# A change to a kernel

A Trainium2 kernel in raw Bass. Each change is traced through the code before it is run; then its result is given, and at the end why.

## The inputs

From the reference program:

~~~python
kernel_name = 'mk_seq_preln_d1_jaxref_r8_8492e7'
~~~

The reference program's inputs, by name, type and shape:

~~~text
L0_attn_x: float32 [2, 1024, 128]
L0_attn_h_filter: float32 [4, 128]
L0_attn_g_filter: float32 [4, 128]
L0_attn_h_synth: float32 [4, 128]
L0_attn_g_synth: float32 [4, 128]
L0_attn_norm_gamma: float32 [128]
L0_attn_norm_beta: float32 [128]
L0_ffn_gate_w: float32 [16, 128]
L0_ffn_up_w: float32 [16, 512, 128]
L0_ffn_up_b: float32 [16, 512]
L0_ffn_gw: float32 [16, 512, 128]
L0_ffn_gb: float32 [16, 512]
L0_ffn_down_w: float32 [16, 128, 512]
L0_ffn_down_b: float32 [16, 128]
L0_ffn_sh_gate_w: float32 [256, 128]
L0_ffn_sh_up_w: float32 [256, 128]
L0_ffn_sh_down_w: float32 [128, 256]
~~~

## The kernel

This version passes the check below. Parts that the changes do not touch are left out, as marked.

~~~python
from contextlib import ExitStack
import concourse.bass as bass
from concourse import mybir
ALU = mybir.AluOpType
ACT = mybir.ActivationFunctionType
AX = mybir.AxisListType
F32 = mybir.dt.float32
F16 = mybir.dt.float16
BF16 = mybir.dt.bfloat16
I32 = mybir.dt.int32
U32 = mybir.dt.uint32
U16 = mybir.dt.uint16
P = 128
LN_EPS = 1e-5
ATTN_EPS = 1e-6
HEAD = 8
def wavelet_attention_moe(nc, x, packed, weights, shared, down_b, out):
    NB, SEQ, C = x.shape
    TOK = NB * SEQ
    E, _, KINDS, FT, _ = weights.shape
    SHT = shared.shape[1] // KINDS
    CAP = -(-TOK * 2 // E)
    BLK = TOK // 256
    BPB = BLK // NB
    NT = TOK // P
    N1, N2 = SEQ // 2, SEQ // 4
    ROW = C + E
    GBUF = 6
    CH = CAP // P
    BITS = 30
    LOW = 14
    HI = 16
    h_rows = nc.dram_tensor("h_rows", [TOK, ROW], F32)
    ctx = ExitStack()
    with ctx:
        ctx.enter_context(nc.allow_low_precision(reason="exact integers"))
        def sb(name, shape, dt=F32):
            return ctx.enter_context(nc.sbuf_tensor(name, shape, dt))
        def sem(name):
            return ctx.enter_context(nc.semaphore(name))
        bank = [ctx.enter_context(nc.psum_tensor(f"bank{i}", [P, 512], F32)) for i in range(8)]
        ident = sb("ident", [P, P])
        same8 = sb("same8", [P, P])
        same8_bf = sb("same8_bf", [P, P], BF16)
        earlier = sb("earlier", [P, P], BF16)
# ... lines 46 to 49 left out
        consts = sb("consts", [P, packed.shape[1]])
        taps = consts[:, 0:16]
        gate_wT = consts[:, 16:32]
        biasT = consts[:, 32:160].rearrange("p (k j e) -> p k j e", k=2, j=FT)
        gamma_bc = consts[:, 160:160 + C]
        beta_bc = consts[:, 160 + C:160 + 2 * C]
        kvz = sb("kvz", [P, NB, C + C // HEAD])
        rden = sb("rden", [P, NB, N2 // P, C // HEAD])
        attn_tok = sb("attn_tok", [P, NB, N2 // P, C])
        comb = sb("comb", [P, 2, 3])
        diag = sb("diag", [P, 14, P])
        sh_wT = sb("sh_wT", [P, 6, P])
        x_tok = sb("x_tok", [P, NT, C])
        x1 = sb("x1", [P, NT, C])
        hrow = sb("hrow", [P, NT, ROW])
        hT = sb("hT", [P, NT, P])
        wT = sb("wT", [P, E, KINDS, FT, P])
        area = sb("area", [P, 2048 + 4 * 514 + 2 * 516 + 2 * 514 * 2 + 4 * 258])
        at = [0]
        def carve(n, base=None):
            if base is not None:
                at[0] = base
            a = area[:, at[0]:at[0] + n]
            at[0] += n
            return a
# ... lines 75 to 82 left out
        one_lo = carve(2048).bitcast(F16).rearrange("p (n b e) -> p n b e", b=HI, e=8)
        sel = carve(5 * 256).rearrange("p (k n) -> p k n", k=5)
        key = carve(3 * 128).bitcast(U16).rearrange("p (k n) -> p k n", k=3)
        bits = carve(512).bitcast(I32).rearrange("p (k n) -> p k n", k=2)
# ... lines 87 to 102 left out
        SGB = 1024 // CAP
        sgate_e = sgate[:, :, :].rearrange("p t n -> p (t n)").rearrange("p (s n) -> p s n", n=CAP)
        UP_BANKS = [bank[i] for i in (0, 1, 2, 6, 7)]
        def up_bank(q):
            return UP_BANKS[q % len(UP_BANKS)]
# ... lines 108 to 110 left out
        rstd = sb("rstd", [P, NT])
# ... lines 112 to 131 left out
        s_rstd = sem("s_rstd")
        s_const = sem("s_const")
        s_shift = sem("s_shift")
        s_pad = sem("s_pad")
        s_xnv = sem("s_xnv")
# ... lines 137 to 142 left out
        s_kT = sem("s_kT")
        s_attn = sem("s_attn")
        s_attnT = sem("s_attnT")
        s_apv = sem("s_apv")
        s_apa = sem("s_apa")
        s_up2h = sem("s_up2h")
        s_up2 = sem("s_up2")
        s_r1v = sem("s_r1v")
        s_r1a = sem("s_r1a")
        s_stats = sem("s_stats")
        s_aff = sem("s_aff")
        s_x1b = sem("s_x1b")
        s_hnv = sem("s_hnv")
        s_hna = sem("s_hna")
        s_xnT = sem("s_xnT")
        s_xp = sem("s_xp")
        s_l1 = sem("s_l1")
        s_l2 = sem("s_l2")
        s_exp = sem("s_exp")
        s_q = sem("s_q")
        s_qvT = sem("s_qvT")
        s_kv = sem("s_kv")
        s_kvm = sem("s_kvm")
        s_nd = sem("s_nd")
        s_up1 = sem("s_up1")
        s_t = sem("s_t")
        s_hTp = sem("s_hTp")
        s_hT = sem("s_hT")
        s_logit = sem("s_logit")
        s_score = sem("s_score")
        s_scT = sem("s_scT")
        s_hrow = sem("s_hrow")
# ... lines 175 to 211 left out
        PHASE = ((1, 0), (0, 1), (1, 1), (0, 2))
        TAPS = (((0, 0), (1, 1), (2, 2)), ((3, 1), (4, 2)))
        def tap_sum(f, k):
            return (taps[:, 8 + 4 * f:9 + 4 * f], comb[:, f, 2:3], taps[:, 11 + 4 * f:12 + 4 * f],
                    comb[:, f, 0:1], comb[:, f, 1:2])[k]
        NORMS = [("x", 0), ("x", 1), ("t", 0), ("t", 1), ("x1", 0), ("t", 2), ("x1", 1), ("t", 3), ("x1", 2), ("x1", 3)]
        def norm_no(kind, g):
            return NORMS.index((kind, g)) + 1
        def norm_tiles_of(n):
            kind, g = NORMS[n - 1]
            return tiles(g) if kind == "x" else group(g)
        LAST = NT // 4 - 1
        def group(g):
            return slice(4 * g, 4 * g + 4)
        def psum_t(i):
            return bank[i // 4][:, (i % 4) * P:(i % 4 + 1) * P]
        def tiles(b):
            return slice(b * NT // NB, (b + 1) * NT // NB)
        ROUNDS = [b for b in range(BITS - LOW - 2, -1, -2)] + [b for b in range(LOW - 2, -1, -2)]
        PERIOD = 5
        block = ctx.enter_context(nc.Block())
        @block.sync
        def _(sp):
            def load_x(b):
                sp.dma_start(x_tok[:, tiles(b), :].rearrange("p (k r) c -> p k (r c)", r=2),
                             x_v[:, b * BPB:(b + 1) * BPB, :]).then_inc(s_x[b], 16)
            load_x(0)
            sp.dma_start(consts[:, :], packed).then_inc(s_const, 16)
            load_x(1)
            sp.dma_start(sh_wT[:, :, :], shared).then_inc(s_shw, 16)
            for e in range(E):
                sp.dma_start(wT[:, e, :, :, :], weights[e]).then_inc(s_wT[e], 16)
            for b in range(NB):
                sp.wait_ge(s_hna, 2 * (b + 1))
                if b == NB - 1:
                    sp.wait_ge(s_hnv, 1)
                sp.wait_ge(s_hrow, 1)
                sp.dma_start(h_v[:, b * BPB:(b + 1) * BPB, :],
                             hrow[:, tiles(b), :].rearrange("p (k r) c -> p k (r c)", r=2)).then_inc(s_hstore, 16)
            sp.dma_start(down_b_bc[:, :, :].rearrange("p e c -> p (e c)"),
                         down_b.rearrange("e c -> (e c)").partition_broadcast(P)).then_inc(s_db_in, 16)
            for n in range(NT // 4):
                sp.wait_ge(s_base, n + 1)
                sp.dma_start(out_v[:, 2 * n:2 * n + 2, :],
                             x1[:, 4 * n:4 * n + 4, :].rearrange("p (k r) c -> p k (r c)", r=2)).then_inc(s_store, 16)
            sp.wait_ge(s_hstore, 16 * NB)
            sp.wait_ge(s_store, 16 * (NT // 4))
            sp.wait_ge(s_scat, 16 * CH * E)
        @block.gpsimd
        def _(pool):
            step = [0]
            def link(ins):
                step[0] += 1
                ins.then_inc(s_pool, 1)
                pool.wait_ge(s_pool, step[0])
            link(pool.memset(ident[:, :], 0.0))
            pool.affine_select(out=ident[:, :], in_=ident[:, :], compare_op=ALU.not_equal, fill=1.0, base=0,
                               pattern=[[-1, P]], channel_multiplier=1).then_inc(s_ident, 1)
            pool.memset(half_pow[:, :], -0.5)
# ... lines 271 to 289 left out
            link(pool.affine_select(out=sel_lo[:, :], in_=sel_lo[:, :], compare_op=ALU.is_ge, fill=0.0, base=7,
                                    pattern=[[-1, P]], channel_multiplier=8))
            pool.iota(token_no[:, :], pattern=[[1, 2], [256, BLK], [0, E]], base=0, channel_multiplier=2,
                      allow_small_or_imprecise_dtypes=True).then_inc(s_masks, 1)
            def norm_scale(n):
                w = norm_tiles_of(n)
                pool.wait_ge(s_stats, n)
                pool.tensor_tensor(rstd[:, w], var_eps[:, w], half_pow[:, w], ALU.pow).then_inc(s_rstd, 1)
            norm_scale(1)
            norm_scale(2)
            pool.wait_ge(s_const, 16)
            pool.wait_ge(s_xp, 4)
            acc, part = h1p[:, 1, 1:N1 + 1], sgate[:, 0, :]
            for k, (r, o) in enumerate(PHASE):
                dst = part if k else acc
                link(pool.tensor_tensor(dst, xp[:, r, 1, o:o + N1], taps[:, 4 + k:5 + k].to_broadcast([P, N1]), ALU.mult))
                if k:
                    ins = pool.tensor_tensor(acc, acc, part, ALU.add)
                    if k < 3:
                        link(ins)
            ins.then_inc(s_h1p, 1)
            pool.wait_ge(s_xnv, NB)
            pool.wait_ge(s_xna, NB)
            pool.tensor_tensor(x_tok[:, :, :], x_tok[:, :, :],
                               beta_bc.unsqueeze(1).to_broadcast([P, NT, C]), ALU.add).then_inc(s_xb, 1)
            for n in range(3, len(NORMS) + 1):
                norm_scale(n)
            def shared_add(n):
                pool.wait_ge(s_shdn, n + 1)
                x1_n = x1[:, group(n), :].rearrange("p i c -> p (i c)")
                pool.tensor_tensor(x1_n, sh_down[:, :], x1_n, ALU.add).then_inc(s_base, 1)
            pool.wait_ge(s_hna, LAST + 1)
            pool.wait_ge(s_hnv, 1)
            for n in range(LAST + 1):
                for t in range(SHT):
                    pool.wait_ge(s_shsil, SHT * n + t + 1)
                    pool.wait_ge(s_shupe, SHT * n + t + 1)
                    if n >= 2:
                        pool.wait_ge(s_shout, n - 1)
                    pool.tensor_tensor(sh_hid[:, n % 2, t, :], sh_up[:, t, :], sgate[:, t, :], ALU.mult).then_inc(s_shhid, 1)
                if n:
                    shared_add(n - 1)
            def gather(e):
                g, k = divmod(e, 8)
                if e % 8 == 0:
                    pool.wait_ge(s_rows, g + 1)
                if e >= GBUF:
                    pool.wait_ge(s_eo, CH * (e - GBUF + 1))
                for c in range(CH):
                    pool.indirect_dma_start(out=gath[:, e % GBUF, c, :], out_offset=None, in_=h_rows[:, :],
                                            in_offset=bass.IndirectOffsetOnAxis(ap=rows[:, g, c, k:k + 1], axis=0),
                                            ).then_inc(s_gath[e % GBUF], 16)
            def scatter(e):
                g, k = divmod(e, 8)
                if e == 0:
                    pool.wait_ge(s_store, 16 * (NT // 4))
                else:
                    pool.wait_ge(s_scat, 16 * CH * e)
                for c in range(CH):
                    pool.wait_ge(s_eo, CH * e + c + 1)
                    pool.indirect_dma_start(out=out_rows, in_=eo[:, e % 2, c, :], in_offset=None,
                                            out_offset=bass.IndirectOffsetOnAxis(ap=rows[:, g, c, k:k + 1], axis=0),
                                            compute_op=ALU.add).then_inc(s_scat, 16)
            pool.wait_ge(s_hstore, 16 * NB)
            for e in range(GBUF - 1):
                gather(e)
                if e == 3:
                    shared_add(LAST)
            for e in range(E):
                if e + GBUF - 1 < E:
                    gather(e + GBUF - 1)
                scatter(e)
        def weigh(act, e):
            act.wait_ge(s_eb, e + 1)
            for c in range(CH):
                act.activation(eo[:, e % 2, c, :], eo[:, e % 2, c, :], ACT.Copy,
                               scale=gath[:, e % GBUF, c, C + e:C + e + 1]).then_inc(s_eo, 1)
        @block.scalar
        def _(act):
            def diagonals(first, scales):
                for k, scale in enumerate(scales):
                    last = act.activation(diag[:, first + k, :], ident[:, :], ACT.Copy, scale=scale)
                last.then_inc(s_diag, 1)
            def norm_tiles(those, dst, src):
                for i in those:
                    last = act.activation(dst(i), src(i), ACT.Identity, bias=shift[:, i:i + 1],
                                          scale=rstd[:, i:i + 1])
                return last
            def norm_x(b):
                act.wait_ge(s_shift, b + 1)
                norm_tiles(range(8 * b + 1, 8 * b + 8, 2), lambda i: xn_tok[:, i, :],
                           lambda i: x_tok[:, i, :]).then_inc(s_xna, 1)
            def keep_xp(b, r):
                act.wait_ge(s_xnT, 2 * b + r + 1)
                act.copy(xp[:, r, b, 1:N1 + 1], bank[2 * b + r][:, :]).then_inc(s_xp, 1)
            act.wait_ge(s_ident, 1)
            act.wait_ge(s_const, 16)
            diagonals(0, [taps[:, 4 + k:5 + k] for k in range(4)])
            norm_x(0)
            act.wait_ge(s_pad, 1)
            keep_xp(0, 0)
            keep_xp(0, 1)
            norm_x(1)
            keep_xp(1, 0)
            keep_xp(1, 1)
            act.wait_ge(s_comb, 1)
            diagonals(9, [tap_sum(1, k) for k in range(5)])
            diagonals(4, [tap_sum(0, k) for k in range(5)])
            act.wait_ge(s_h1, 1)
            act.copy(h1p[:, 0, 1:N1 + 1], bank[4][:, :]).then_inc(s_h1a, 1)
            act.wait_ge(s_l2, 1)
            act.activation(expf[:, :], l2f[:, :], ACT.Exp).then_inc(s_exp, 1)
            act.wait_ge(s_qvT, 1)
            act.copy(vT[:, :], bank[6][:, :]).then_inc(s_vT, 1)
            act.wait_ge(s_qvT, 2)
            act.copy(kT[:, :], bank[7][:, :]).then_inc(s_kT, 1)
            act.wait_ge(s_attnT, 2)
            act.copy(ap_[:, 1, 1:N2 + 1], bank[7][:, 0:N2]).then_inc(s_apa, 1)
            for b in range(NB):
                act.wait_ge(s_up2, b + 1)
                act.copy(r1p[:, b, 2:N1 + 2:2], bank[5 + b][:, 0:N2]).then_inc(s_r1a, 1)
            def normalise_sum(g):
                act.wait_ge(s_shift, norm_no("t", g))
                norm_tiles(range(4 * g, 4 * g + 4), lambda i: x1[:, i, :], psum_t).then_inc(s_aff, 1)
            def features(g):
                act.wait_ge(s_shift, norm_no("x1", g))
                norm_tiles(range(4 * g, 4 * g + (2 if g == LAST else 4)), lambda i: hrow[:, i, 0:C],
                           lambda i: x1[:, i, :]).then_inc(s_hna, 1)
            def keep_hT(g):
                act.wait_ge(s_hTp, g + 1)
                act.copy(hT[:, group(g), :].rearrange("p i t -> p (i t)"), bank[6 + g % 2][:, :]).then_inc(s_hT, 1)
            normalise_sum(0)
            normalise_sum(1)
            for g in range(LAST + 1):
                if g + 2 <= LAST:
                    normalise_sum(g + 2)
                features(g)
                if g:
                    keep_hT(g - 1)
            keep_hT(LAST)
            act.wait_ge(s_logit, 1)
            act.activation(sel[:, 0, :], bank[4][:, 0:256], ACT.Sigmoid).then_inc(s_score, 1)
            act.wait_ge(s_score, 1)
            act.copy(hrow[:, :, C:ROW].rearrange("p (k r) e -> p k r e", r=2),
                     sel[:, 0, :].rearrange("p (r e k) -> p k r e", r=2, e=E)).then_inc(s_hrow, 1)
            def keep_down(n):
                act.wait_ge(s_shout, n + 1)
                if n:
                    act.wait_ge(s_base, n)
                act.copy(sh_down[:, :], bank[4][:, :]).then_inc(s_shdn, 1)
            for n in range(LAST + 1):
                for t in range(SHT):
                    if n:
                        act.wait_ge(s_shhid, SHT * (n - 1) + t + 1)
                    act.wait_ge(s_shg, SHT * n + t + 1)
                    act.activation(sgate[:, t, :], bank[t][:, :], ACT.Silu).then_inc(s_shsil, 1)
                    act.wait_ge(s_shu, SHT * n + t + 1)
                    act.copy(sh_up[:, t, :], bank[2 + t][:, :]).then_inc(s_shupe, 1)
                if n:
                    keep_down(n - 1)
            keep_down(LAST)
            for q in range(E * FT):
                e, j = divmod(q, FT)
                act.wait_ge(s_gu, q + 1)
                if q >= SGB:
# ... lines 455 to 461 left out
        def _(dve):
            step = [0]
            def link(ins):
                step[0] += 1
                ins.then_inc(s_dve, 1)
                dve.wait_ge(s_dve, step[0])
            def row_stats(n, src):
                w = norm_tiles_of(n)
                for i in range(w.start, w.stop):
                    last = dve.bn_stats(stats[:, i, :], src(i))
                link(last)
                for i in range(w.start, w.stop):
                    last = dve.bn_aggr(mean_var[:, i, :], stats[:, i, :])
                link(last)
                dve.tensor_scalar(var_eps[:, w], mean_var[:, w, 1], LN_EPS, None, ALU.add).then_inc(s_stats, 1)
            def norm_shift(n):
                w = norm_tiles_of(n)
                dve.wait_ge(s_rstd, n)
                dve.scalar_tensor_tensor(shift[:, w], mean_var[:, w, 0], -1.0, rstd[:, w], ALU.mult, ALU.mult).then_inc(s_shift, 1)
            def norm_tiles(those, dst, src):
                for i in those:
                    last = dve.tensor_scalar(dst(i), src(i), rstd[:, i:i + 1], shift[:, i:i + 1], ALU.mult, ALU.add)
                return last
            dve.wait_ge(s_ident, 1)
            dve.tensor_reduce(pick[:, :], ident[:, :].rearrange("p (a e) -> p e a", e=8), AX.X, ALU.add)
            tok = lambda i: x_tok[:, i, :]
            dve.wait_ge(s_x[0], 16)
            row_stats(1, tok)
            dve.wait_ge(s_const, 16)
            syn = taps[:, 8:16].rearrange("p (f k) -> p f k", f=2)
            dve.tensor_tensor(comb[:, :, 0:1], syn[:, :, 0:1], syn[:, :, 1:2], ALU.add)
            dve.tensor_tensor(comb[:, :, 1:2], syn[:, :, 2:3], syn[:, :, 3:4], ALU.add)
            dve.tensor_tensor(comb[:, :, 2:3], syn[:, :, 1:2], syn[:, :, 2:3], ALU.add).then_inc(s_comb, 1)
            dve.wait_ge(s_x[1], 16)
            row_stats(2, tok)
            for b in range(NB):
                norm_shift(b + 1)
                dve.wait_ge(s_shift, b + 1)
                norm_tiles(range(8 * b, 8 * b + 8, 2), lambda i: xn_tok[:, i, :], tok).then_inc(s_xnv, 1)
            for b in range(NB):
                dve.wait_ge(s_xp, 2 * b + 2)
                dst = l1p[:, b, 1:N1 + 1]
                for k, (r, o) in enumerate(PHASE):
                    src = xp[:, r, b, o:o + N1]
                    if k == 0:
                        ins = dve.tensor_scalar(dst, src, taps[:, 0:1], None, ALU.mult)
                    else:
                        ins = dve.scalar_tensor_tensor(dst, src, taps[:, k:k + 1], dst, ALU.mult, ALU.add)
                    if k < 3:
                        link(ins)
                ins.then_inc(s_l1, 1)
            dve.wait_ge(s_l1, NB)
            def level2(dst, t0):
                link(dve.tensor_scalar(dst, l1p[:, :, 0:N1:2], taps[:, t0:t0 + 1], None, ALU.mult))
                for k in range(1, 4):
                    ins = dve.scalar_tensor_tensor(dst, l1p[:, :, k:k + N1:2], taps[:, t0 + k:t0 + k + 1], dst,
                                                   ALU.mult, ALU.add)
                    if k < 3:
                        link(ins)
                return ins
# ... lines 522 to 533 left out
            dve.tensor_tensor(kvz[:, :, 0:C], bank[6][:, 0:256].rearrange("p (b n) -> p b n", b=NB),
                              same8[:, :].unsqueeze(1).to_broadcast([P, NB, P]), ALU.mult).then_inc(s_kvm, 1)
            dve.wait_ge(s_nd, 1)
            nd = [bank[6 + b][:, 0:2 * (C + 16)].rearrange("p (t c) -> p t c", t=2) for b in range(NB)]
# ... lines 538 to 540 left out
            for b in range(NB):
                dve.tensor_tensor(attn_tok[:, b, :, :].rearrange("p t (h d) -> p t h d", d=HEAD),
                                  nd[b][:, :, 0:C].rearrange("p t (h d) -> p t h d", d=HEAD),
                                  rden[:, b, :, :].unsqueeze(3).to_broadcast([P, N2 // P, C // HEAD, HEAD]),
                                  ALU.mult).then_inc(s_attn, 1)
            dve.wait_ge(s_attnT, 1)
            dve.tensor_copy(ap_[:, 0, 1:N2 + 1], bank[6][:, 0:N2]).then_inc(s_apv, 1)
            dve.wait_ge(s_up2h, 1)
            for b in range(NB):
                dve.wait_ge((s_apv, s_apa)[b], 1)
                dst = r1p[:, b, 1:N1 + 1:2]
                for k, o in TAPS[0]:
                    ins = dve.scalar_tensor_tensor(dst, ap_[:, b, o:o + N2], tap_sum(0, k),
                                                   dst if k else bank[4][:, b * N2:(b + 1) * N2], ALU.mult, ALU.add)
                    if k < 2:
                        link(ins)
                ins.then_inc(s_r1v, 1)
            def x1_t(i):
                return x1[:, i, :]
            def stats_of_sum(g):
                dve.wait_ge(s_up1, g + 1)
                row_stats(norm_no("t", g), psum_t)
            def block_out(g):
                dve.wait_ge(s_aff, g + 1)
                link(dve.tensor_tensor(x1[:, group(g), :], x1[:, group(g), :],
                                       gamma_bc.unsqueeze(1).to_broadcast([P, 4, C]), ALU.mult))
                if g == 0:
                    dve.wait_ge(s_xb, 1)
                dve.tensor_tensor(x1[:, group(g), :], x1[:, group(g), :], x_tok[:, group(g), :], ALU.add).then_inc(s_x1b, 1)
            def stats_of_x1(g):
                dve.wait_ge(s_x1b, g + 1)
                row_stats(norm_no("x1", g), x1_t)
            stats_of_sum(0)
            norm_shift(norm_no("t", 0))
            for g in range(LAST + 1):
                if g < LAST:
                    stats_of_sum(g + 1)
                block_out(g)
                if g:
                    norm_shift(norm_no("x1", g - 1))
                if g < LAST:
                    norm_shift(norm_no("t", g + 1))
                stats_of_x1(g)
            norm_shift(norm_no("x1", LAST))
            dve.wait_ge(s_shift, len(NORMS))
            norm_tiles(range(4 * LAST + 2, 4 * LAST + 4), lambda i: hrow[:, i, 0:C], x1_t).then_inc(s_hnv, 1)
            dve.wait_ge(s_scT, 1)
            link(dve.tensor_copy(score2[:, :].rearrange("p (t r) -> p r t", r=2),
                                 bank[5][:, 0:256].rearrange("p (r t) -> p r t", r=2)))
            high, low1, both = (key[:, k, :] for k in range(3))
            link(dve.tensor_scalar(bits[:, 0, :], score2[:, :].bitcast(I32), LOW, None, ALU.arith_shift_right))
            dve.tensor_copy(high, bits[:, 0, :])
            thr, reached, cand, base, ktab = (search[:, a:b] for a, b in ((0, 1), (1, 2), (2, 5), (5, 8), (8, 11)))
            dve.memset(thr, 0.0)
            for k in range(3):
                dve.memset(cand[:, k:k + 1], float((k + 1) << ROUNDS[0]))
                last = dve.memset(ktab[:, k:k + 1], float(k + 1))
            link(last)
            keys = high
            for r, bit in enumerate(ROUNDS):
# ... lines 601 to 604 left out
                if r == 0:
                    link(dve.tensor_scalar(bits[:, 1, :], score2[:, :].bitcast(I32), (1 << LOW) - 1, None, ALU.bitwise_and))
                    dve.tensor_scalar(low1, bits[:, 1, :], 1.0, None, ALU.add)
                if bit:
                    dve.wait_ge(s_dve, step[0])
                    link(dve.scalar_tensor_tensor(base, ktab, float(1 << (bit - 2)), thr.to_broadcast([P, 3]), ALU.mult, ALU.add))
                dve.wait_ge(s_tot, r + 1)
                link(dve.tensor_scalar(search[:, 11:14], bank[5][:, 509:512], float(CAP), 0.0, ALU.is_ge, ALU.add,
                                       accum_out=reached))
                if bit:
                    link(dve.scalar_tensor_tensor(cand, reached.to_broadcast([P, 3]), float(1 << bit), base, ALU.mult, ALU.add))
                ins = dve.scalar_tensor_tensor(thr, reached, float(1 << bit), thr, ALU.mult, ALU.add)
                step[0] += 1
                ins.then_inc(s_dve, 1)
# ... lines 619 to 632 left out
            dve.tensor_scalar(eq, both, thr, 0.0, ALU.is_equal, ALU.add,
                              accum_out=cnt[:, 2:3]).then_inc(s_cnt, 1)
            dve.wait_ge(s_cnt, len(ROUNDS) + 1)
            dve.tensor_tensor_scan(scan_gt, gt, gt, 0.0, ALU.add, ALU.max)
            link(dve.tensor_tensor_scan(scan_eq, eq, eq, 0.0, ALU.add, ALU.max))
            dve.wait_ge(s_tot, len(ROUNDS) + 1)
            dve.scalar_tensor_tensor(slot_gt, scan_gt, bank[5][:, 510:511], gt, ALU.add, ALU.mult)
            dve.scalar_tensor_tensor(slot_eq, scan_eq, bank[5][:, 511:512], eq, ALU.add, ALU.mult).then_inc(s_pos, 1)
            dve.wait_ge(s_posT, 1)
            link(dve.tensor_scalar(slot_i[:, 0, :].rearrange("p (r k e) -> p r k e", r=2, k=BLK),
# ... lines 643 to 647 left out
            def one_hot(dst, k, g):
                part = slot_h[:, k, :].rearrange("p (n e) -> p n e", e=8)[:, g::2, :]
                for a in range(HI):
                    last = dve.tensor_scalar(dst[:, g::2, a, :], part, float(a), None, ALU.is_equal)
                return last
            def times_token(g):
                lo = one_lo[:, g::2, :, :]
                tok_g = token_no[:, :].rearrange("p (n e) -> p n e", e=8)[:, g::2, :]
                return dve.tensor_tensor(lo, lo, tok_g.unsqueeze(2).to_broadcast([P, NT, HI, 8]), ALU.mult)
            def own_expert(g):
                dve.wait_ge(s_tab, g + 1)
                link(dve.tensor_tensor(ext[:, 0:P].rearrange("p (b e) -> p b e", e=8),
                                       bank[6 + g][:, 0:P].rearrange("p (b e) -> p b e", e=8),
                                       pick[:, :].unsqueeze(1).to_broadcast([P, HI, 8]), ALU.mult))
                dve.tensor_reduce(itab[:, g * HI:(g + 1) * HI], ext[:, 0:P].rearrange("p (b e) -> p b e", e=8), AX.X,
                                  ALU.add).then_inc(s_itab, 1)
            def keep_table(g):
                dve.wait_ge(s_itT, g + 1)
                dve.tensor_copy(itabT[:, g * P:(g + 1) * P], bank[5][0:HI, 0:P]).then_inc(s_itTe, 1)
            def slot_rows(g):
                dve.wait_ge(s_spread, g + 1)
                link(dve.tensor_tensor(ext[:, P:2 * P].rearrange("p (g e a) -> p g e a", g=CH, e=8),
                                       bank[5][:, P:2 * P].rearrange("p (g a e) -> p g e a", g=CH, e=8),
                                       pick[:, :].unsqueeze(1).unsqueeze(1).to_broadcast([P, CH, 8, 8]), ALU.mult))
                dve.tensor_reduce(rows[:, g, :, :].rearrange("p c e -> p (c e)"),
                                  ext[:, P:2 * P].rearrange("p (m a) -> p m a", a=8), AX.X, ALU.add).then_inc(s_rows, 1)
# ... lines 674 to 685 left out
            def keep_x(e):
                dve.wait_ge(s_xsT, e + 1)
                if e >= 2:
                    dve.wait_ge(s_gu, FT * (e - 1))
                dve.tensor_copy(xselT[:, e % 2, :], bank[5][:, 0:CAP]).then_inc(s_xs, 1)
            def add_bias(e):
                dve.wait_ge(s_dn, e + 1)
                if e >= 2:
                    dve.wait_ge(s_scat, 16 * CH * (e - 1))
                dve.tensor_tensor(eo[:, e % 2, :, :], bank[3 + e % 2][:, 0:CAP].rearrange("p (c d) -> p c d", c=CH),
                                  down_b_bc[:, e, :].unsqueeze(1).to_broadcast([P, CH, C]), ALU.add).then_inc(s_eb, 1)
            dve.wait_ge(s_db_in, 16)
            keep_x(0)
            for q in range(E * FT):
                e, j = divmod(q, FT)
                dve.wait_ge(s_sil, q + 1)
                if e >= 2:
                    dve.wait_ge(s_dn, e - 1)
                dve.scalar_tensor_tensor(hidden[:, e % 2, j, :], up_bank(q)[:, 0:CAP], biasT[:, 0, j, e:e + 1],
                                         sgate_e[:, q % SGB, :], ALU.add, ALU.mult).then_inc(s_hid, 1)
                if j == 1 and e > 0:
                    add_bias(e - 1)
                if j == 2 and e + 1 < E:
                    keep_x(e + 1)
            add_bias(E - 1)
        @block.tensor
        def _(pe):
            pe.wait_ge(s_ident, 1)
            def stay_warm(n, spare):
                for _ in range(n):
                    pe.matmul(spare[:, 0:P], ident[:, :], ident[:, :], start=True, stop=True)
            stay_warm(18, bank[7])
            for b in range(NB):
                for r in range(2):
                    pe.wait_ge((s_xnv, s_xna)[r], b + 1)
                    for k in range(BPB):
                        last = pe.transpose(bank[2 * b + r][:, k * P:(k + 1) * P], xn_tok[:, 2 * (b * BPB + k) + r, :],
                                            ident[:, :])
                    last.then_inc(s_xnT, 1)
            pe.wait_ge(s_diag, 1)
            pe.wait_ge(s_xp, 2)
            for k, (r, o) in enumerate(PHASE):
                last = pe.matmul(bank[4][:, :], diag[:, k, :], xp[:, r, 0, o:o + N1], start=(k == 0), stop=(k == 3))
            last.then_inc(s_h1, 1)
            def place(n, t):
                blk, par = divmod(4 * n + t, 2)
                return blk // BPB, par, (blk % BPB) * P, bank[n][:, t * P:(t + 1) * P]
            def add_xn(n):
                pe.wait_ge(s_xp, 2 * (n // 2) + 2)
                for t in range(4):
                    b, par, m0, dst = place(n, t)
                    pe.matmul(dst, xp[:, par, b, m0 + 1:m0 + 1 + P], ident[:, :], start=(t == 0), stop=False,
                              skip_group_check=True)
            def synth(n, those, band, d0):
                for t in those:
                    b, par, m0, dst = place(n, t)
                    for k, o in TAPS[par]:
                        last = pe.matmul(dst, band[:, b, m0 + o:m0 + o + P], diag[:, d0 + k, :], start=False,
                                         stop=(d0 == 4 and o == 2), skip_group_check=True)
                return last
            def synth2_high(n, those=range(4)):
                if n // 2 == 0:
                    pe.wait_ge(s_h1a, 1)
                else:
                    pe.wait_ge(s_h1p, 1)
                pe.wait_ge(s_diag, 2)
                synth(n, those, h1p, 9)
            def synth2_low(n):
                pe.wait_ge(s_diag, 3)
                pe.wait_ge(s_r1v, n // 2 + 1)
                pe.wait_ge(s_r1a, n // 2 + 1)
                synth(n, range(4), r1p, 4).then_inc(s_up1, 1)
# ... lines 758 to 790 left out
            for b in range(NB):
                pe.wait_ge(s_attn, b + 1)
                for t in range(2):
                    last = pe.transpose(bank[6 + b][:, t * P:(t + 1) * P], attn_tok[:, b, t, :], ident[:, :])
                last.then_inc(s_attnT, 1)
            def synth1_odd(b, band, d0):
                for k, o in TAPS[1]:
                    last = pe.matmul(bank[5 + b][:, 0:N2], diag[:, d0 + k, :], band[:, b, o:o + N2],
                                     start=(d0 == 9 and k == 3), stop=(d0 == 4 and o == 2), skip_group_check=True)
                return last
            synth1_odd(0, h2p, 9)
            pe.wait_ge(s_diag, 3)
            pe.wait_ge(s_apv, 1)
            synth1_odd(0, ap_, 4).then_inc(s_up2, 1)
            synth1_odd(1, h2p, 9)
            synth2_low(0)
            pe.wait_ge(s_apa, 1)
            synth1_odd(1, ap_, 4).then_inc(s_up2, 1)
            synth2_high(1, (2, 3))
            synth2_low(1)
            for n in (2, 3):
                synth2_high(n)
                synth2_low(n)
            def features_T(n):
                pe.wait_ge(s_hna, n + 1)
                if n == LAST:
                    pe.wait_ge(s_hnv, 1)
                if n >= 2:
                    pe.wait_ge(s_hT, n - 1)
                for t in range(4):
                    last = pe.transpose(bank[6 + n % 2][:, t * P:(t + 1) * P], hrow[:, 4 * n + t, 0:C], ident[:, :])
                last.then_inc(s_hTp, 1)
            def router(n):
                pe.wait_ge(s_hT, n + 1)
                for i in range(4 * n, 4 * n + 4):
                    blk, par = divmod(i, 2)
                    o = par * P + blk
                    last = pe.matmul(bank[4][:, o:par * P + P:BLK], hT[:, i, :], gate_wT, start=True, stop=True)
                return last
            WARM_T = (8, 8, 2, 4)
            WARM_1 = 2
            WARM_I, WARM_E, WARM_S, WARM_L, WARM_C = 0, 0, 3, 3, 3
            for g in range(LAST + 1):
                pe.wait_ge(s_x1b, g + 1)
                stay_warm(WARM_T[g], bank[5])
                features_T(g)
                if g:
                    router(g - 1)
            last = router(LAST)
            last.then_inc(s_logit, 1)
            stay_warm(WARM_L, bank[6])
            pe.wait_ge(s_score, 1)
            for r in range(2):
                last = pe.transpose(bank[5][:, r * P:(r + 1) * P], sel[:, 0, r * P:(r + 1) * P], ident[:, :])
            last.then_inc(s_scT, 1)
            pe.wait_ge(s_masks, 1)
            def count(n):
                pe.wait_ge(s_cnt, n)
                pe.matmul(bank[5][:, 509:512], same8_bf[:, :], cnt[:, 0:3], start=True, stop=True).then_inc(s_tot, 1)
            def shared_up(n, t, kind):
                if n:
                    pe.wait_ge((s_shsil, s_shupe)[kind], SHT * (n - 1) + t + 1)
                rhs = hT[:, 4 * n:4 * n + 4, :].rearrange("p i t -> p (i t)")
                pe.matmul(bank[2 * kind + t][:, :], sh_wT[:, 2 * kind + t, :], rhs, start=True,
                          stop=True).then_inc((s_shg, s_shu)[kind], 1)
            def shared_down(n, t):
                pe.wait_ge(s_shhid, SHT * (n + 1))
                if n:
                    pe.wait_ge(s_shdn, n)
                for k in range(SHT):
                    last = pe.matmul(bank[4][:, t * P:(t + 1) * P], sh_hid[:, n % 2, k, t * P:(t + 1) * P], sh_wT[:, 4 + k, :],
                                     start=(k == 0), stop=(k == SHT - 1))
                if t == 3:
                    last.then_inc(s_shout, 1)
            stay_warm(WARM_C, bank[6])
            pe.wait_ge(s_shw, 16)
            pe.wait_ge(s_scT, 1)
            for r in range(len(ROUNDS)):
                count(r + 1)
                n, part = divmod(r, PERIOD)
                if n < LAST and part < 4:
                    shared_up(n, part // 2, part % 2)
                    if n:
                        shared_down(n - 1, part)
                else:
                    stay_warm(WARM_S, bank[6])
            pe.wait_ge(s_cnt, len(ROUNDS) + 1)
            pe.matmul(bank[5][:, 510:511], earlier[:, :], cnt[:, 1:2], start=True, stop=True)
            pe.matmul(bank[5][:, 511:512], same8_bf[:, :], cnt[:, 1:2], start=True, stop=False)
            pe.matmul(bank[5][:, 511:512], earlier[:, :], cnt[:, 2:3], start=False, stop=True).then_inc(s_tot, 1)
            pe.wait_ge(s_pos, 1)
            for r in range(2):
                pe.matmul(bank[5][:, r * P:(r + 1) * P], score2[:, r:256:2], ident[:, :], start=True, stop=False)
                last = pe.matmul(bank[5][:, r * P:(r + 1) * P], sel[:, 4, r:256:2], ident[:, :], start=False, stop=True)
            last.then_inc(s_posT, 1)
            for t in range(4):
                shared_down(LAST - 1, t)
                shared_up(LAST, t // 2, t % 2)
            stay_warm(WARM_I, bank[6])
            def table(g):
                pe.wait_ge(s_hot, g + 1)
                for i in range(NT):
                    n = 2 * i + g
                    last = pe.matmul(bank[6 + g][:, 0:P], one_hi[:, n, :, :].rearrange("p a e -> p (a e)"),
                                     one_lo[:, n, :, :].rearrange("p b e -> p (b e)"), start=(i == 0), stop=(i == NT - 1))
                last.then_inc(s_tab, 1)
            def turn_table(g):
                pe.wait_ge(s_itab, g + 1)
                pe.transpose(bank[5][0:HI, 0:P], itab[:, g * HI:(g + 1) * HI], ident[:, :]).then_inc(s_itT, 1)
            def spread(g):
                pe.wait_ge(s_itTe, g + 1)
                pe.matmul(bank[5][:, P:2 * P], sel_lo[:, :], itabT[:, g * P:(g + 1) * P], start=True,
                          stop=True).then_inc(s_spread, 1)
            table(0)
            turn_table(0)
            spread(0)
            table(1)
            pe.wait_ge(s_shupe, SHT * (LAST + 1))
            stay_warm(WARM_1, bank[3])
            pe.wait_ge(s_rows, 1)
            turn_table(1)
            spread(1)
            def turn_x(e):
                pe.wait_ge(s_gath[e % GBUF], 16 * CH * (e // GBUF + 1))
                if e == 0:
                    pe.wait_ge(s_rows, 2)
                else:
                    pe.wait_ge(s_xs, e)
                for c in range(CH):
                    last = pe.transpose(bank[5][:, c * P:(c + 1) * P], gath[:, e % GBUF, c, 0:C], ident[:, :])
                last.then_inc(s_xsT, 1)
            LAG = 3
# ... lines 923 to 939 left out
            for q in range(E * FT):
# ... lines 941 to 944 left out
                if q >= len(UP_BANKS):
                    pe.wait_ge(s_hid, q - len(UP_BANKS) + 1)
                pe.matmul(up_bank(q)[:, 0:CAP], wT[:, e, 0, j, :], xselT[:, e % 2, :], start=True, stop=True)
                pe.matmul(up_bank(q)[:, CAP:2 * CAP], wT[:, e, 1, j, :], xselT[:, e % 2, :], start=True,
                          stop=True).then_inc(s_gu, 1)
                if q >= LAG:
                    down(q - LAG)
# ... lines 952 to 955 left out
_OUTS = [((2, 1024, 128), 'float32')]
def _laid_out(inputs):
# ... lines 958 to 961 left out
    E, F, D = ffn("up_w").shape
# ... lines 963 to 975 left out
def kernel(**inputs):
# ... lines 977 to 982 left out
    for name, a in _laid_out(inputs).items():
        arrays[f"in_{name}_dram"] = a
        args.append(nc.dram_tensor(f"in_{name}_dram", a.shape, _mybir.dt.from_np(a.dtype), kind="ExternalInput").ap())
    for i, (shape, dtype) in enumerate(_OUTS):
        dt = _mybir.dt.from_np(_np.dtype(dtype))
        args.append(nc.dram_tensor(f"out_{i}_dram", shape, dt, kind="ExternalOutput").ap())
# ... lines 989 to 992 left out
~~~

## The check

Each version is built for the chip and then run in the instruction-level simulator with its race detector on. The run must end, and the outputs must be finite and agree with the reference within bounds. A version can fail by a data race, a semaphore race, a deadlock, NaN or inf, wrong values, a read of memory that it has not written, or a refusal by the build. The simulator fills memory that was never written with NaN and refuses most reads of bytes that still belong to an earlier tile.

## Change 1, to the kernel above

~~~diff
--- before.py
+++ after.py
@@ -59,6 +59,10 @@
         comb = sb("comb", [P, 2, 3])
         diag = sb("diag", [P, 14, P])
         sh_wT = sb("sh_wT", [P, 6, P])
+        centre = sb("centre", [P, P])
+        gate_cT = sb("gate_cT", [P, E])
+        x1T = sb("x1T", [P, 2, 512])
+        logits = sb("logits", [P, 256])
         x_tok = sb("x_tok", [P, NT, C])
         x1 = sb("x1", [P, NT, C])
         hrow = sb("hrow", [P, NT, ROW])
@@ -152,7 +156,12 @@
         s_stats = sem("s_stats")
         s_aff = sem("s_aff")
         s_x1b = sem("s_x1b")
-        s_hnv = sem("s_hnv")
+        s_centre = sem("s_centre")
+        s_gcp = sem("s_gcp")
+        s_gc = sem("s_gc")
+        s_x1Tp = sem("s_x1Tp")
+        s_x1T = sem("s_x1T")
+        s_scaled = sem("s_scaled")
         s_hna = sem("s_hna")
         s_xnT = sem("s_xnT")
         s_xp = sem("s_xp")
@@ -243,8 +252,6 @@
                 sp.dma_start(wT[:, e, :, :, :], weights[e]).then_inc(s_wT[e], 16)
             for b in range(NB):
                 sp.wait_ge(s_hna, 2 * (b + 1))
-                if b == NB - 1:
-                    sp.wait_ge(s_hnv, 1)
                 sp.wait_ge(s_hrow, 1)
                 sp.dma_start(h_v[:, b * BPB:(b + 1) * BPB, :],
                              hrow[:, tiles(b), :].rearrange("p (k r) c -> p k (r c)", r=2)).then_inc(s_hstore, 16)
@@ -318,8 +325,6 @@
                 pool.wait_ge(s_shdn, n + 1)
                 x1_n = x1[:, group(n), :].rearrange("p i c -> p (i c)")
                 pool.tensor_tensor(x1_n, sh_down[:, :], x1_n, ALU.add).then_inc(s_base, 1)
-            pool.wait_ge(s_hna, LAST + 1)
-            pool.wait_ge(s_hnv, 1)
             for n in range(LAST + 1):
                 for t in range(SHT):
                     pool.wait_ge(s_shsil, SHT * n + t + 1)
@@ -385,6 +390,8 @@
             act.wait_ge(s_ident, 1)
             act.wait_ge(s_const, 16)
             diagonals(0, [taps[:, 4 + k:5 + k] for k in range(4)])
+            act.wait_ge(s_gcp, 1)
+            act.copy(gate_cT[:, :], bank[6][:, 0:E]).then_inc(s_gc, 1)
             norm_x(0)
             act.wait_ge(s_pad, 1)
             keep_xp(0, 0)
@@ -413,22 +420,29 @@
                 norm_tiles(range(4 * g, 4 * g + 4), lambda i: x1[:, i, :], psum_t).then_inc(s_aff, 1)
             def features(g):
                 act.wait_ge(s_shift, norm_no("x1", g))
-                norm_tiles(range(4 * g, 4 * g + (2 if g == LAST else 4)), lambda i: hrow[:, i, 0:C],
+                norm_tiles(range(4 * g, 4 * g + 4), lambda i: hrow[:, i, 0:C],
                            lambda i: x1[:, i, :]).then_inc(s_hna, 1)
+            def keep_x1T(g):
+                act.wait_ge(s_x1Tp, g + 1)
+                act.copy(x1T[:, g % 2, :], bank[6 + g % 2][:, :]).then_inc(s_x1T, 1)
             def keep_hT(g):
                 act.wait_ge(s_hTp, g + 1)
                 act.copy(hT[:, group(g), :].rearrange("p i t -> p (i t)"), bank[6 + g % 2][:, :]).then_inc(s_hT, 1)
             normalise_sum(0)
             normalise_sum(1)
-            for g in range(LAST + 1):
-                if g + 2 <= LAST:
-                    normalise_sum(g + 2)
-                features(g)
-                if g:
-                    keep_hT(g - 1)
-            keep_hT(LAST)
-            act.wait_ge(s_logit, 1)
-            act.activation(sel[:, 0, :], bank[4][:, 0:256], ACT.Sigmoid).then_inc(s_score, 1)
+            keep_x1T(0)
+            normalise_sum(2)
+            features(0)
+            keep_x1T(1)
+            normalise_sum(3)
+            features(1)
+            keep_x1T(2)
+            keep_x1T(3)
+            act.wait_ge(s_scaled, 1)
+            act.activation(sel[:, 0, :], logits[:, :], ACT.Sigmoid).then_inc(s_score, 1)
+            features(2)
+            keep_hT(0)
+            features(3)
             act.wait_ge(s_score, 1)
             act.copy(hrow[:, :, C:ROW].rearrange("p (k r) e -> p k r e", r=2),
                      sel[:, 0, :].rearrange("p (r e k) -> p k r e", r=2, e=E)).then_inc(s_hrow, 1)
@@ -438,6 +452,8 @@
                     act.wait_ge(s_base, n)
                 act.copy(sh_down[:, :], bank[4][:, :]).then_inc(s_shdn, 1)
             for n in range(LAST + 1):
+                if n:
+                    keep_hT(n)
                 for t in range(SHT):
                     if n:
                         act.wait_ge(s_shhid, SHT * (n - 1) + t + 1)
@@ -484,6 +500,7 @@
                 return last
             dve.wait_ge(s_ident, 1)
             dve.tensor_reduce(pick[:, :], ident[:, :].rearrange("p (a e) -> p e a", e=8), AX.X, ALU.add)
+            dve.tensor_scalar(centre[:, :], ident[:, :], -1.0 / C, None, ALU.add).then_inc(s_centre, 1)
             tok = lambda i: x_tok[:, i, :]
             dve.wait_ge(s_x[0], 16)
             row_stats(1, tok)
@@ -582,8 +599,11 @@
                     norm_shift(norm_no("t", g + 1))
                 stats_of_x1(g)
             norm_shift(norm_no("x1", LAST))
-            dve.wait_ge(s_shift, len(NORMS))
-            norm_tiles(range(4 * LAST + 2, 4 * LAST + 4), lambda i: hrow[:, i, 0:C], x1_t).then_inc(s_hnv, 1)
+            dve.wait_ge(s_logit, 1)
+            dve.tensor_tensor(logits[:, :].rearrange("p (r e k) -> p r e k", r=2, e=E),
+                              bank[4][:, 0:256].rearrange("p (r e k) -> p r e k", r=2, e=E),
+                              rstd[:, :].rearrange("p (k r) -> p r k", r=2).unsqueeze(2).to_broadcast([P, 2, E, BLK]),
+                              ALU.mult).then_inc(s_scaled, 1)
             dve.wait_ge(s_scT, 1)
             link(dve.tensor_copy(score2[:, :].rearrange("p (t r) -> p r t", r=2),
                                  bank[5][:, 0:256].rearrange("p (r t) -> p r t", r=2)))
@@ -715,6 +735,9 @@
                 for _ in range(n):
                     pe.matmul(spare[:, 0:P], ident[:, :], ident[:, :], start=True, stop=True)
             stay_warm(18, bank[7])
+            pe.wait_ge(s_centre, 1)
+            pe.wait_ge(s_const, 16)
+            pe.matmul(bank[6][:, 0:E], centre[:, :], gate_wT, start=True, stop=True).then_inc(s_gcp, 1)
             for b in range(NB):
                 for r in range(2):
                     pe.wait_ge((s_xnv, s_xna)[r], b + 1)
@@ -813,32 +836,41 @@
                 synth2_low(n)
             def features_T(n):
                 pe.wait_ge(s_hna, n + 1)
-                if n == LAST:
-                    pe.wait_ge(s_hnv, 1)
+                if n == 0:
+                    pe.wait_ge(s_x1T, LAST + 1)
                 if n >= 2:
                     pe.wait_ge(s_hT, n - 1)
                 for t in range(4):
                     last = pe.transpose(bank[6 + n % 2][:, t * P:(t + 1) * P], hrow[:, 4 * n + t, 0:C], ident[:, :])
                 last.then_inc(s_hTp, 1)
+            def turn_x1(n):
+                pe.wait_ge(s_x1b, n + 1)
+                if n >= 2:
+                    pe.wait_ge(s_x1T, n - 1)
+                for t in range(4):
+                    last = pe.transpose(bank[6 + n % 2][:, t * P:(t + 1) * P], x1[:, 4 * n + t, :], ident[:, :])
+                last.then_inc(s_x1Tp, 1)
             def router(n):
-                pe.wait_ge(s_hT, n + 1)
-                for i in range(4 * n, 4 * n + 4):
-                    blk, par = divmod(i, 2)
+                pe.wait_ge(s_x1T, n + 1)
+                for t in range(4):
+                    blk, par = divmod(4 * n + t, 2)
                     o = par * P + blk
-                    last = pe.matmul(bank[4][:, o:par * P + P:BLK], hT[:, i, :], gate_wT, start=True, stop=True)
+                    last = pe.matmul(bank[4][:, o:par * P + P:BLK], x1T[:, n % 2, t * P:(t + 1) * P], gate_cT[:, :],
+                                     start=True, stop=True)
                 return last
             WARM_T = (8, 8, 2, 4)
             WARM_1 = 2
             WARM_I, WARM_E, WARM_S, WARM_L, WARM_C = 0, 0, 3, 3, 3
+            pe.wait_ge(s_gc, 1)
             for g in range(LAST + 1):
-                pe.wait_ge(s_x1b, g + 1)
                 stay_warm(WARM_T[g], bank[5])
-                features_T(g)
+                turn_x1(g)
                 if g:
                     router(g - 1)
             last = router(LAST)
             last.then_inc(s_logit, 1)
-            stay_warm(WARM_L, bank[6])
+            features_T(0)
+            stay_warm(WARM_L, bank[4])
             pe.wait_ge(s_score, 1)
             for r in range(2):
                 last = pe.transpose(bank[5][:, r * P:(r + 1) * P], sel[:, 0, r * P:(r + 1) * P], ident[:, :])
@@ -850,6 +882,7 @@
             def shared_up(n, t, kind):
                 if n:
                     pe.wait_ge((s_shsil, s_shupe)[kind], SHT * (n - 1) + t + 1)
+                pe.wait_ge(s_hT, n + 1)
                 rhs = hT[:, 4 * n:4 * n + 4, :].rearrange("p i t -> p (i t)")
                 pe.matmul(bank[2 * kind + t][:, :], sh_wT[:, 2 * kind + t, :], rhs, start=True,
                           stop=True).then_inc((s_shg, s_shu)[kind], 1)
@@ -862,7 +895,7 @@
                                      start=(k == 0), stop=(k == SHT - 1))
                 if t == 3:
                     last.then_inc(s_shout, 1)
-            stay_warm(WARM_C, bank[6])
+            features_T(1)
             pe.wait_ge(s_shw, 16)
             pe.wait_ge(s_scT, 1)
             for r in range(len(ROUNDS)):
@@ -872,8 +905,8 @@
                     shared_up(n, part // 2, part % 2)
                     if n:
                         shared_down(n - 1, part)
-                else:
-                    stay_warm(WARM_S, bank[6])
+                elif n < LAST - 1:
+                    features_T(n + 2)
             pe.wait_ge(s_cnt, len(ROUNDS) + 1)
             pe.matmul(bank[5][:, 510:511], earlier[:, :], cnt[:, 1:2], start=True, stop=True)
             pe.matmul(bank[5][:, 511:512], same8_bf[:, :], cnt[:, 1:2], start=True, stop=False)
~~~

### Trace

**1. Hunks in order.**
- New SBUF buffers: `centre` [P,P], `gate_cT` [P,E], `x1T` [P,2,512] and `logits` [P,256].
- Semaphore `s_hnv` is removed. `s_centre`, `s_gcp`, `s_gc`, `s_x1Tp`, `s_x1T` and `s_scaled` are added.
- sync: the `s_hnv` wait before the last h store goes.
- gpsimd: the `s_hna`/`s_hnv` waits before the shared loop go.
- scalar: copies `bank[6][:, 0:E]` to `gate_cT`. `features` covers four tiles in every group. `keep_x1T` is new. The sigmoid reads `logits`. `keep_hT(n)` moves into the shared loop.
- vector: makes `centre`. The two-tile hrow norm is replaced by a multiply of `bank[4][:, 0:256]` by `rstd` into `logits`.
- tensor: a `centre` matmul into bank 6. `turn_x1` goes to banks 6 and 7. `router` reads `x1T`. `features_T(0)` follows the logits. `stay_warm(WARM_L, bank[6])` becomes `bank[4]`. `shared_up` waits for `s_hT`. `features_T(1)` and `features_T(n + 2)` replace warm-up runs.

**2. Centred gate.** DVE writes `centre` after `s_ident` and increments `s_centre`. PE waits for it and for `s_const` 16, then writes `bank[6][:, 0:E]`. ACT waits for `s_gcp` 1 and copies. Could this block? ACT has already met `s_const`, and DVE reaches `centre` after `s_ident` alone, so all three engines advance. PE next waits for `s_xp` 2 before its later phases, and ACT issues those copies after the `gate_cT` copy on a strict FIFO queue. `pe.wait_ge(s_gc, 1)` stands before the router loop.

**3. turn_x1, keep_x1T and router.** Trips on PE:
- g=0: warm into bank 5, then x1b≥1, bank 6, x1Tp=1.
- g=1: x1b≥2, bank 7, x1Tp=2; then router(0) waits for x1T≥1.
- g=2: x1b≥3 and x1T≥1, bank 6; then router(1) waits for x1T≥2.
- g=3: x1b≥4 and x1T≥2, bank 7; then router(2).
- After the loop, router(3) waits for x1T≥4.

Does overwriting half `n % 2` of `x1T` outrun the router? `keep_x1T(2)` needs x1Tp 3, which comes from `turn_x1(2)`, issued after router(0) on PE. Matmuls complete in program order, so half 0 has been read. `keep_x1T(3)` likewise follows router(1).

The earlier occupants of banks 5 and 6, the `r1a` copies, were closed by `pe.wait_ge(s_r1a, n // 2 + 1)` at value 2. Bank 7 had its ACT reader closed by `s_apa`.

**4. Can ACT and DVE stall?** ACT order is sums 0 and 1, x1T(0), sum 2, features(0), x1T(1), sum 3, features(1), x1T(2), x1T(3). `keep_x1T(0)` needs x1b 1. DVE's `block_out(0)` needs aff 1 and `s_xb`. `stats_of_sum(1)` before it needs only `s_up1`. `block_out(2)` needs aff 3, which follows x1T(0) only. `block_out(3)` needs aff 4, which follows features(1) and so the shift `norm_no("x1", 1)`. DVE issues that after `block_out(2)` and before `block_out(3)`. No cycle results.

**5. The logits multiply.** Column `par*P + blk + e*BLK` matches `(r e k)`, with BLK=8 and E=16. `rstd` viewed `(k r)` gives tile 2k+r. By then DVE has passed `norm_shift(norm_no("x1", LAST))`, which waits for `s_rstd` 10, so every `rstd` tile holds its x1 value. Only one input is PSUM. Removing the mean through I−1/C is algebraically the same as the shift. Values are right provided bank 4 still holds the logits when read.

**6. Does bank 4 hold still during that read?** PE lines in order:

`last.then_inc(s_logit, 1)`
`features_T(0)`
`stay_warm(WARM_L, bank[4])`
`pe.wait_ge(s_score, 1)`

DVE: `dve.wait_ge(s_logit, 1)`, then reads `bank[4][:, 0:256]`, incrementing `s_scaled`. WARM_L is 3, so PE writes `bank[4][:, 0:128]` three times with `start=True`.

What stands between `s_logit` and those writes? Only `features_T(0)`: it waits for `s_hna` 1 and `s_x1T` 4. `s_hna` 1 is features(0) on ACT, issued long before. `s_x1T` 4 is `keep_x1T(3)`, which router(3) had already needed. The `s_hT` wait applies only for n≥2. None of these follows the DVE multiply. `s_scaled` is waited for by ACT alone, and `s_score` by PE only after the warm-up matmuls.

So the PE write and the DVE read share the first 128 columns of bank 4 on all partitions, and nothing orders them. The Trainium skill's PSUM page states that TensorE writing while VectorE reads one bank and quadrant raises `PSUM_COLLISION`, with wrong data for the reader. Beforehand the spare was bank 6, while the logit reader was on bank 4; now the spare is the bank being read. Four transposes separate `s_logit` from the warm-up, which gives delay but no order.

**7. Remaining places.** The removed gpsimd waits protected x1 against `shared_add`. That write needs `s_shdn` 1, and `keep_down(0)` follows features(3) on ACT in FIFO order; PE's turns ended before `keep_x1T`. This holds. The first h store waits `s_hna` 2 and the second 4, with `s_hrow`; all four features increments now cover whole groups.

**8. Shared rounds.** ROUNDS has 8+7=15 entries. r=4 gives n=0, so `features_T(2)` waits for hna 3 and s_hT 1. r=9 gives `features_T(3)`, waiting for s_hT 2. r=14 has n=2 and does nothing. At r=5 `shared_up(1)` needs s_hT 2: ACT's `keep_hT(1)` comes after n=0's trips, fed by r=0..3, and hTp 2 was raised before the loop. At r=10 s_hT 3 needs `keep_down(0)`, fed by `shared_down(0)` at r=5..8. The last `shared_up(3)` needs hTp 4, from r=9. No deadlock appears. `table(0)` on bank 6 and `table(1)` on bank 7 come after `shared_up` has waited for s_hT 3 and 4.

**9. Weighing.** Parts of `down`, `_laid_out` and `kernel` are left out and do not bear on this. The one fault found is the warm-up in bank 4 against DVE's logits read. It is present on every schedule as an unordered pair, and overwritten logits would be only its consequence. The race detector should report it first.

Verdict before the run: it fails with a data race (chance of passing: 4 in 100).

### Result

The version failed with a data race.

~~~text
PsumBankConflict: PSUM bank conflict (core 0): DVE READ(bank4) and the earlier PE WRITE(bank4) both use PSUM bank 4, partitions 0-31, and nothing orders them: the earlier instruction is PE instruction #227 and engine DVE is only synchronized with PE instructions through #220.
Prior Instruction I-1979 :  PE Matmult out=[dt.float32@bank4_set:[[512, 128], [1, 128]]] in=[dt.float32@ident_set:[[128, 128], [1, 128]], dt.float32@ident_set:[[128, 128], [1, 128]]] start_tensor_calc=True stop_tensor_calc=True tile_size=(128, 128) tile_position=(0, 0) 
Current Instruction I-1111 : DVE TensorTensor wait:S[s_logit]>=1 out=[dt.float32@logits_set:[[256, 128], [1, 256]]] in=[dt.float32@bank4_set:[[512, 128], [1, 256]], dt.float32@rstd_set:[[16, 128], [1, 2], [0, 16], [2, 8]]] op=AluOpType.mult  update:S[s_scaled]++1
~~~

## Trying a fix

Step 6 found this fault. PE instruction #227 (I-1979) is a warm-up matmul into bank 4. I-1111 is DVE's multiply into `logits`, which waits for `s_logit` 1 and so is synchronized with PE through #220 only. The warm-up needs a bank with no open reader.

~~~diff
--- before.py
+++ after.py
@@ -871,5 +871,5 @@
             last.then_inc(s_logit, 1)
             features_T(0)
-            stay_warm(WARM_L, bank[4])
+            stay_warm(WARM_L, bank[5])
             pe.wait_ge(s_score, 1)
             for r in range(2):
~~~

Bank 5's last reader, the copy counted by `s_r1a`, is closed, and `stay_warm(WARM_T[g], bank[5])` already uses it. The score transposes follow in PE order, and DVE reads them only after `s_scT`. Bank 6 would collide with `keep_hT(0)`. Later bank 4 writes follow `s_score`, hence `s_scaled`. What remains is a fault hidden behind this one: reuse in left-out lines, or a routing choice changed by the rounding of the centred gate. Chance of passing: 88 in 100.

The patched version passed the check.

The run confirms the cause: with the warm-up in bank 5 the check passes (not run on a chip). The patch cures the fault. It adds no wait and gives up neither the three warm-up matmuls nor any overlap. The forecast's two remaining worries, reuse in left-out lines and a routing choice changed by rounding, did not show in this run. The printed code shows no other place to mend.

## Why change 1 failed

The deciding rule is in the PSUM skill page: two engines on one bank and quadrant need an order between them, whichever bytes they touch. Before the change the warm-up wrote bank 6, which had no pending reader, while ACT read the logits in bank 4. That choice of spare was the protection.

On a chip the results could be wrong too (not run): the page says that a collision is not arbitrated and returns wrong data to the reader. A warm-up that finished first would replace logits.

The trace in hindsight. The forecast before the run was right, by the right cause. Step 6 decided it.

Step 4 is false at "aff 4, which follows features(1)". `normalise_sum(3)` raises aff 4 and stands before `features(1)`. It follows `features(0)` and `keep_x1T(1)`, so the shift it inherits from a features call is that of ("x1", 0); its own wait, `s_shift` 8 for ("t", 3), still puts it after shift 7, that of ("x1", 1). The finding of no cycle stands.

Step 2 is false at "PE next waits for `s_xp` 2". The next wait is `(s_xnv, s_xna)[r]` at 1; `s_xp` 2 comes after the transposes and `s_diag`.

The patched version differs from the failing one only in the spare bank, so its pass bears out steps 5, 7 and 8 for the simulator: values, removed waits and no deadlock. Step 6 rested on no left-out line; step 8 takes the increments of `s_cnt` inside the rounds from lines that are left out.

To carry over. When a filler or warm-up matmul is moved to another PSUM bank, list the reads and writes of other engines in the bank's quadrants that it writes and that are still pending at that point on PE. For each, find the PE wait before the filler that follows it. A later PE wait does not count. An access that is itself ordered after the filler does not collide, but it must not need data that the filler replaced.
